# A change to a kernel

A Trainium2 kernel in raw Bass. Each change is traced through the code before it is run; then its result is given, and at the end why.

## The inputs

From the reference program:

~~~python
kernel_name = 'mk_conv_preact_d2_conv_nchw384_r2_e15f68'
~~~

The reference program's inputs, by name, type and shape:

~~~text
x: float32 [16, 192, 32, 32]
L0_conv_in_proj_w: float32 [844, 192]
L0_conv_conv_w: float32 [448, 1, 3, 3]
L0_conv_conv_b: float32 [448]
L0_conv_dt_bias: float32 [12]
L0_conv_A_log: float32 [12]
L0_conv_D: float32 [12]
L0_conv_norm_w: float32 [384]
L0_conv_norm_b: float32 [384]
L0_conv_out_proj_w: float32 [192, 384]
L1_conv_W_proj: float32 [416, 192]
L1_conv_b_proj: float32 [416]
L1_conv_A_log: float32 [192, 16]
L1_conv_D: float32 [192]
L1_conv_dt_bias: float32 [192]
L1_conv_W_out: float32 [192, 192]
L1_conv_b_out: float32 [192]
~~~

## The kernel

This version passes the check below. Parts that the changes do not touch are left out, as marked.

~~~python
from contextlib import ExitStack
import concourse.bass as bass
from concourse import mybir
ALU = mybir.AluOpType
ACT = mybir.ActivationFunctionType
F32 = mybir.dt.float32
BF16 = mybir.dt.bfloat16
AX_X = mybir.AxisListType.X
P = 128
B, C, H, W = 16, 192, 32, 32
L = H * W
Q = 128
NCH = L // Q
CB_ = C - P
GROUP = 6
GEPS = 1e-5
LEPS = 1e-5
DI = 384
NS = 32
NH = 12
HD = 32
XM = DI // P
CONVD = DI + 2 * NS
PROJ0 = 2 * DI + 2 * NS + NH
ZD = DI + NH
HPB = 4
NRB = NH // HPB
MASKED = -1e30
S1 = 16
PROJ1 = 2 * C + 2 * S1
BLK = 32
SG = P // BLK
NG = S1 // SG
NB = C // BLK
WB = P // BLK
HALF = L // 2
CPH = HALF // Q
HU = NG * NB
UNITS = 2 * HU
SLOTS = UNITS
FILLS = 9
FILL_AT = (4, 4, 5, 5, 6, 6, 6, 7, 7)
CONV_UNITS = ((0, 0), (0, 1), (1, 0), (1, 1), (3, 0), (2, 0), (2, 1))
NCONV = len(CONV_UNITS)
BC_UNIT = 4
CONV_AT = (9, 9, 10, 10, 11, 12, 12)
STORE_AT = ((0, 8), (1, 9), (3, 10), (2, 11))
STAGED_FILLS = (2, 4, 9, 6)
IM_AT = (10, 10, 11, 12, 12, 13, 13)
IM_SLOTS = 3
CONV_BANKS = (6, 7, 6, 7, 5, 6, 7)
PW = W + 1
NBLK = CONVD // BLK
IMROWS = 18
IML = IMROWS * PW
STAGE = (H + 2) * PW + 2
BSTAGE = IML + 2
def evacuated(u):
    return u - (u > BC_UNIT)
SSD_AT = 14
SSD_LAST = 9
PRE_AT = SSD_AT + 2 * (NCH - 1) + SSD_LAST
P1_AT = (4, 4, 5, 8, 9, 10)
END_AT = (37, 10)
END_STEPS = 4
COL_DB, COL_D, COL_BC = C, 2 * P, 2 * C
WCOLS = 2 * C + 2 * S1
PIECE = (0, 2)
MID = 1
P1_TILES = (("dA", 0), ("BC", 0), ("xA", 0), ("xdB", 0), ("xdB", 1), ("dA", 1), ("xA", 1), ("BC", 1))
K_BC, K_XA, K_MID, K_D2, K_X2 = 2, 3, 5, 6, 7
K_ALL = len(P1_TILES)
BC_STORE_AT, MID_STORE_AT, LAST_STORE_AT = 5, 6, 8
SLOTS_DU, DRING, WRING, HRING, CRING = 4, 3, 2, 3, 6
LEAD = 3
BATCH = 4
BATCHES = UNITS // BATCH
HALF_BATCHES = HU // BATCH
WIDE = NG * WB
WIDE_BATCHES = WIDE // BATCH
def unit(i):
    p = i % HU
    if p < WIDE:
        return p // WB, p % WB
    return (p - WIDE) // (NB - WB), WB + (p - WIDE) % (NB - WB)
def last_of_group(i0, g):
    return i0 + WIDE + (NB - WB) * (g + 1) - 1
def block_load(i):
    return i // HU * NB + unit(i)[1]
LOADS = 2 * NB
FIRST_USE = [min(i for i in range(UNITS) if block_load(i) == j) for j in range(LOADS)]
LAST_USE = [max(i for i in range(UNITS) if block_load(i) == j) for j in range(LOADS)]
class Signal:
    def __init__(self, sem, per_image):
        self.sem, self.per_image = sem, per_image
    def at(self, n, k):
        return n * self.per_image + k
class Steps:
    def __init__(self, eng, raised, n):
        self.eng, self.raised, self.n, self.done = eng, raised, n, 0
    def __call__(self, ins):
        self.done += 1
        ins.then_inc(self.raised.sem, 1)
        self.eng.wait_ge(self.raised.sem, self.raised.at(self.n, self.done))
def build(nc, scratch, x_d, inw_d, cw_d, cb_d, dtb_d, alog0_d, d0_d, nw_d, nb_d, outw_d,
          wp_d, bp_d, alog1_d, d1_d, dtb1_d, wo_d, bo_d, out_d):
    with ExitStack() as ctx:
        def sb(name, shape, dt=F32):
            return ctx.enter_context(nc.sbuf_tensor(name, shape, dt))
        def sem(name):
            return ctx.enter_context(nc.semaphore(name))
        def sig(name, per_image):
            return Signal(sem(name), per_image)
        bank = [ctx.enter_context(nc.psum_tensor(f"bank{i}", [P, 512], F32)) for i in range(8)]
        B_GATE, B_OUT, B_YSUM = 0, 1, 2
        B_XY, B_CBT, B_STATE = 3, 4, 5
        B_LAST = ((6, 7), (0, 1))
        FILL_BANKS = (3, 4, 5)
        B_CSUM = 3
        ROW_BANKS = (6, 6, 7)
        P1_BANKS = (3, 4, 5, 6, 7, 0, 5, 6)
        ident = sb("ident", [P, P])
        identb = sb("identb", [P, P], BF16)
        upper = sb("upper", [P, P])
        ones = sb("ones", [P, P])
        maskneg = sb("maskneg", [P, P], BF16)
        sel = sb("sel", [P, BLK])
        ga = sb("ga", [P, 43 * GROUP])
        gb = sb("gb", [P, 43 * GROUP])
        neghalf = sb("neghalf", [P, 2])
        wt0a = sb("wt0a", [P, PROJ0])
        wt0b = sb("wt0b", [P, PROJ0])
        wo0 = sb("wo0", [P, XM, 2 * P])
        wt1a = sb("wt1a", [P, WCOLS])
        wt1b = sb("wt1b", [P, WCOLS])
        wo1a = sb("wo1a", [P, C])
        wo1b = sb("wo1b", [P, C])
        diag1a = sb("diag1a", [P, P])
        diag1b = sb("diag1b", [P, P])
        cwx = sb("cwx", [3 * BLK, NBLK, 3])
        wcv = sb("wcv", [3 * BLK, NBLK * 3, BLK])
        cb = sb("cb", [P, XM + 1])
        dtb = sb("dtb", [P, NH])
        aneg0 = sb("aneg0", [P, NH])
        dcol = sb("dcol", [P, XM])
        diagd = sb("diagd", [P, XM, P])
        nwc = sb("nwc", [P, XM])
        nbc = sb("nbc", [P, XM])
        aneg1 = sb("aneg1", [P, NG * NB])
        d1c = sb("d1c", [P, 2])
        boc = sb("boc", [P, 2])
        xa = sb("xa", [P, L])
        xb = sb("xb", [CB_, L])
        xna = sb("xna", [P, L])
        xnb = sb("xnb", [P, L])
        st = sb("st", [P, 2, 2, 6])
        mv = sb("mv", [P, 2, 2])
        spare = sb("spare", [P, 1])
        gm = sb("gm", [P, 2])
        gd = sb("gd", [P, 2])
        gq = sb("gq", [P, 2])
        gv = sb("gv", [P, 2])
        gr = sb("gr", [P, 2])
        stage = [sb(f"stage{k}", [P, STAGE]) for k in range(2)]
        bcst = sb("bcst", [P, BSTAGE])
        xs = [sb(f"xs{m}", [P, L]) for m in range(XM)]
        bs = sb("bs", [P, L])
        cs_ = sb("cs_", [P, L])
        dtx = sb("dtx", [P, NCH, NH])
        dte = sb("dte", [P, NCH, NH])
        dtl = sb("dtl", [P, NCH, NH])
        dtu = sb("dtu", [P, NCH, NH])
        dt0 = sb("dt0", [P, NCH, NH])
        da0 = sb("da0", [P, NCH, NH])
        csum = sb("csum", [P, 2, NCH, NH])
        lndt = dtl
        ncs = sb("ncs", [P, NCH, NH])
        cexp = sb("cexp", [P, 2, NCH, NH])
        wend = sb("wend", [P, NCH, NH])
        cbt = sb("cbt", [P, 2, Q])
        state = sb("state", [P, DI])
        lst = sb("lst", [P, 2, 6])
        lmv = sb("lmv", [P, 2, 2])
        lve = sb("lve", [P, 2])
        lrs = sb("lrs", [P, 2])
        ssd = sb("ssd", [P, 2 * NH * Q + 2 * (DI + P) + 4 * 2 * DI])
        at = [0]
        def part(n):
            at[0] += n
            return ssd[:, at[0] - n:at[0]]
        att = part(2 * NH * Q).rearrange("p (a h q) -> p a h q", a=2, q=Q)
        xtok = part(2 * (DI + P)).rearrange("p (a d) -> p a d", a=2)
        xw = part(2 * DI).rearrange("p (a d) -> p a d", a=2)
        yint = part(2 * DI).rearrange("p (a d) -> p a d", a=2)
        y0 = part(2 * DI).rearrange("p (a d) -> p a d", a=2)
        yzt = part(2 * DI).rearrange("p (a m q) -> p a m q", a=2, q=Q)
        im = ssd[:, 0:IM_SLOTS * 4 * IML].rearrange("p (s k d) -> p s k d", k=4, d=IML)
        x1a = [sb(f"x1a{p}", [P, L]) for p in range(2)]
        x1b = [sb(f"x1b{p}", [CB_, L]) for p in range(2)]
        xcm = sb("xcm", [P, 3, HALF])
        bcrep = sb("bcrep", [P, NG, 2, HALF])
        delta = sb("delta", [P, 3, HALF])
        u1 = sb("u1", [P, 3, HALF])
        durep = sb("durep", [P, SLOTS_DU, 2, HALF])
        dec = sb("dec", [P, DRING, HALF])
        wr = sb("wr", [P, WRING, HALF])
        bcm = ssd[0:2 * S1, 12 * HALF:14 * HALF].rearrange("p (h t) -> p h t", h=2)
        kept = scratch.rearrange("a w c l -> a (w c l)").rearrange("a (h c k t) -> a h c k t", h=2, c=C, k=2)
        bc_d = nc.dram_tensor("bc_rows", (2, S1, 2, HALF), F32, kind="Internal").ap()
        staged_d = nc.dram_tensor("staged", (XM + 1, P, STAGE), F32, kind="Internal").ap()
        hst = sb("hst", [P, HRING, HALF])
        carry = sb("carry", [P, HU])
        hc = sb("hc", [P, CRING, HALF])
        y1a = sb("y1a", [P, HALF])
        y1b = sb("y1b", [P, HALF])
        attv = ssd[:, 0:2 * NH * Q]
        sp_e = attv[:, 0:3 * HALF].rearrange("p (c d) -> p c d", d=HALF)
        sp_l = attv[:, 3 * HALF:6 * HALF].rearrange("p (c d) -> p c d", d=HALF)
        s_const = sem("constants_made")
        s_pool = sem("pool_constants")
        s_wload = sem("weights_loaded")
        s_wps = sem("weight_transposed")
        s_wev = sem("weight_copied")
        s_prep = sem("weights_prepared")
        x_loaded = sig("x_loaded", 32)
        stats_ready = sig("stats_ready", 4)
        gmean_ps = sig("gmean_ps", 2)
        gdev_ready = sig("gdev_ready", 2)
        gvar_ps = sig("gvar_ps", 2)
        gve_ready = sig("gve_ready", 2)
        grstd_ready = sig("grstd_ready", 2)
        xn_ready = sig("xn_ready", 4)
        fill_ps = sig("fill_ps", FILLS)
        fill_copied = sig("fill_copied", FILLS)
        im_landed = [sig(f"im_landed{k}", 16 * 3 * len(range(k, NCONV, IM_SLOTS))) for k in range(IM_SLOTS)]
        staged_out = [sig(f"staged_out{m}", 16) for m in range(XM + 1)]
        conv_ps = sig("conv_ps", NCONV)
        conv_done = sig("conv_done", NCONV - 1)
        silu_done = sig("silu_done", 2 * XM + 4)
        dtx_ready = sig("dtx_ready", 1)
        dte_ready = sig("dte_ready", 1)
        dtl_ready = sig("dtl_ready", 1)
        da_ready = sig("da_ready", 1)
        cs_ps = sig("cs_ps", 1)
        csum_ready = sig("csum_ready", 1)
        lndt_ready = sig("lndt_ready", 1)
        ncs_ready = sig("ncs_ready", 1)
        cexp_ready = sig("cexp_ready", 1)
        wexp_ready = sig("wexp_ready", 1)
        wend_ready = sig("wend_ready", 1)
        xt_ps = sig("xt_ps", NCH)
        xt_copied = sig("xt_copied", NCH)
        cb_ps = sig("cb_ps", NCH)
        cbt_copied = sig("cbt_copied", NCH)
        row_ps = sig("row_ps", NCH * NRB)
        row_exp = sig("row_exp", NCH * NRB)
        att_ready = sig("att_ready", 2 * NCH)
        xw_ready = sig("xw_ready", NCH - 1)
        state_ps = sig("state_ps", NCH - 1)
        inter_ps = sig("inter_ps", NCH - 1)
        state_ready = sig("state_ready", NCH - 1)
        yint_ready = sig("yint_ready", NCH - 1)
        y_ps = sig("y_ps", NCH)
        y0_ready = sig("y0_ready", NCH)
        lve_ready = sig("lve_ready", NCH)
        lrs_ready = sig("lrs_ready", NCH)
        ynorm_ready = sig("ynorm_ready", NCH)
        yt_ps = sig("yt_ps", NCH)
        yt_made = sig("yt_made", NCH)
        z_ps = sig("z_ps", NCH)
        gated = sig("gated", NCH)
        o0_ps = sig("o0_ps", NCH)
        x1_ready = sig("x1_ready", 2 * NCH)
        p1_ps = sig("p1_ps", K_ALL)
        p1_copied = sig("p1_copied", K_ALL)
        spe_ready = sig("spe_ready", 3)
# ... lines 277 to 290 left out
        hc_ready = sig("hc_ready", UNITS)
        y_sum_ps = sig("y_sum_ps", BATCHES)
        y1_copied = sig("y1_copied", 4)
        x1_ps = sig("x1_ps", 4)
# ... lines 295 to 302 left out
        def bc(ap, shape):
            return ap.to_broadcast(shape)
        def chunk_at(s, stage):
            c, odd = divmod(s - SSD_AT - stage, 2)
            return c if not odd and 0 <= c < NCH else -1
        def passes(eng, run):
            run(-1, 1, False, False, True)
            run(0, 0, True, False, True)
            with eng.Fori(0, (B - 2) // 2) as i:
                run(2 * i + 1, 1, True, True, True)
                run(2 * i + 2, 0, True, True, True)
            run(B - 1, 1, True, True, False)
            run(B, 0, False, True, False)
# ... lines 316 to 355 left out
            def load(dst, src):
                sp.dma_start(dst, src, allow_slow_non_contiguous=True).then_inc(s_wload, 16)
                n[0] += 1
            def load_x(k):
                sp.dma_start(xa[:, :], x_d[k, 0:P, :]).then_inc(x_loaded.sem, 16)
                sp.dma_start(xb[:, :], x_d[k, P:C, :]).then_inc(x_loaded.sem, 16)
# ... lines 362 to 399 left out
            def keep(par, which, src, piece, done):
                if piece == MID:
                    for h in range(2):
                        sp.dma_start(kept[par, h, P:C, which, :],
                                     src[h * CB_:(h + 1) * CB_, MID, :]).then_inc(done.sem, 16)
                else:
                    h = piece // 2
                    sp.dma_start(kept[par, h, 0:P, which, :], src[:, piece, :]).then_inc(done.sem, 16)
            def keep_rows(h):
                for w in range(2):
                    sp.dma_start(bc_d[h, :, w, :], bcm[w * S1:(w + 1) * S1, h, :]).then_inc(kept_bc.sem, 16)
            def read_block(j, par):
                hf, k = divmod(j, NB)
                src = kept[par, hf, k * BLK:(k + 1) * BLK, :, :].rearrange("d k t -> d (k t)").unsqueeze(0)
                dst = durep[:, j % SLOTS_DU, :, :].rearrange("p k t -> p (k t)")
                sp.dma_start(dst, bc(src, [SG, BLK, 2 * HALF])).then_inc(du_read[j % SLOTS_DU].sem, 16)
            def read_rows(hf, g):
                src = bc_d[hf, SG * g:SG * (g + 1), :, :].rearrange("n w t -> n (w t)").unsqueeze(1)
                dst = bcrep[:, g, :, :].rearrange("p w t -> p (w t)")
                sp.dma_start(dst, bc(src, [SG, BLK, 2 * HALF])).then_inc(bc_read[g].sem, 16)
# ... lines 420 to 452 left out
            def store_staged(n, m):
                sp.wait_ge(fill_copied.sem, fill_copied.at(n, STAGED_FILLS[m]))
                src, w = (stage[m % 2], STAGE) if m < XM else (bcst, BSTAGE)
                sp.dma_start(staged_d[m, :, 0:w], src[:, :]).then_inc(staged_out[m].sem, 16)
# ... lines 457 to 517 left out
        def _(pool):
            done = [0]
            def made_before(ins):
                done[0] += 1
                ins.then_inc(s_pool, 1)
                pool.wait_ge(s_pool, done[0])
# ... lines 524 to 558 left out
            def group_rstd(n, g):
                pool.wait_ge(gve_ready.sem, gve_ready.at(n, g + 1))
                nc.gpsimd.tensor_tensor(gr[:, :], gv[:, :], neghalf[:, :], ALU.pow).then_inc(grstd_ready.sem, 1)
            def scaled_x(n, c):
                pool.wait_ge(xt_copied.sem, xt_copied.at(n, c + 1))
                if c == 0:
                    pool.wait_ge(wend_ready.sem, wend_ready.at(n, 1))
                if c >= 2:
                    pool.wait_ge(state_ps.sem, state_ps.at(n, c - 1))
                nc.gpsimd.tensor_tensor(xw[:, c % 2, :].rearrange("p (h d) -> p h d", d=HD),
                                        xtok[:, c % 2, 0:DI].rearrange("p (h d) -> p h d", d=HD),
                                        bc(wend[:, c, :].unsqueeze(2), [P, NH, HD]), ALU.mult).then_inc(xw_ready.sem, 1)
            def attention(n, c, h0, h1):
                pool.wait_ge(row_exp.sem, row_exp.at(n, NRB * c + h1 // HPB))
                pool.wait_ge(cbt_copied.sem, cbt_copied.at(n, c + 1))
                a = att[:, c % 2, h0:h1, :]
                nc.gpsimd.tensor_tensor(a, a, bc(cbt[:, c % 2, :].unsqueeze(1), [P, h1 - h0, Q]),
                                        ALU.mult).then_inc(att_ready.sem, 1)
            def layer_rstd(n, c):
                pool.wait_ge(lve_ready.sem, lve_ready.at(n, c + 1))
                nc.gpsimd.tensor_tensor(lrs[:, c % 2:c % 2 + 1], lve[:, c % 2:c % 2 + 1], neghalf[:, 0:1],
                                        ALU.pow).then_inc(lrs_ready.sem, 1)
# ... lines 581 to 596 left out
            def second_half(n, s, par):
                for piece in (MID, 2):
                    if s == piece + 1:
                        pool.wait_ge(delta_ready.sem, delta_ready.at(n, piece + 1))
                        pool.wait_ge(p1_copied.sem, p1_copied.at(n, (K_MID, K_X2)[piece - 1]))
                        nc.gpsimd.tensor_tensor(u1[:, piece, :], delta[:, piece, :], xcm[:, piece, :], ALU.mult).then_inc(u1_later.sem, 1)
            def states_by_c(n, i, prev):
                hf, (g, k) = i // HU, unit(i)
                pool.wait_ge(scanned.sem, scanned.at(n, i + 1))
                if k == 0:
                    pool.wait_ge(bc_read[g].sem, bc_read[g].at(n, 16 * (hf + 1)))
                if i == last_of_group(0, 0):
                    pool.wait_ge(kept_bc.sem, kept_bc.at(n, 16 * 4))
                if i >= CRING or prev:
                    pool.wait_ge(y_sum_ps.sem, y_sum_ps.at(n, (i - CRING) // BATCH + 1))
                nc.gpsimd.tensor_tensor(hc[:, i % CRING, :], hst[:, i % HRING, :], bcrep[:, g, 1, :],
                                        ALU.mult).then_inc(hc_ready.sem, 1)
            def run(b, par, scan, end, first):
                for s in range(SLOTS if scan or first else 2):
                    if s < 2:
                        if end:
                            states_by_c(b - 1, UNITS - 2 + s, False)
                    elif scan:
                        states_by_c(b, s - 2, end)
                    if scan:
                        second_half(b, s, par)
                    if first:
                        first_block(b + 1, s)
            passes(pool, run)
        @block.scalar
        def _(act):
# ... lines 628 to 638 left out
            def staged(t, r0):
                return t[:, r0 * PW + 1:r0 * PW + 1 + 16 * PW].rearrange("p (r w) -> p r w", w=PW)[:, :, 0:W]
            def copy_conv(n, u):
                m, h = CONV_UNITS[u]
                act.wait_ge(conv_ps.sem, conv_ps.at(n, u + 1))
                nc.scalar.activation(xs[m][:, h * HALF:(h + 1) * HALF], bank[CONV_BANKS[u]][:, :], ACT.Identity,
                                     bias=cb[:, m:m + 1]).then_inc(conv_done.sem, 1)
# ... lines 646 to 662 left out
            def exp_rows(n, c, r):
                act.wait_ge(row_ps.sem, row_ps.at(n, NRB * c + r + 1))
                if r == 0 and c == 0:
                    act.wait_ge(ncs_ready.sem, ncs_ready.at(n, 1))
                if r == 0 and c >= 2:
                    act.wait_ge(y_ps.sem, y_ps.at(n, c - 1))
                for k in range(HPB):
                    h = HPB * r + k
                    ins = nc.scalar.activation(att[:, c % 2, h, :], bank[ROW_BANKS[r]][:, k * Q:(k + 1) * Q], ACT.Exp,
                                               bias=ncs[:, c, h:h + 1])
                ins.then_inc(row_exp.sem, 1)
# ... lines 674 to 752 left out
            def softplus_parts(n, h, step):
                cc = slice(h, h + 1)
                act.wait_ge(p1_copied.sem, p1_copied.at(n, (1, K_MID, K_D2)[h]))
                act.wait_ge(y_ps.sem, y_ps.at(n, NCH))
                step(nc.scalar.activation(sp_e[:, cc, :], delta[:, cc, :], ACT.Abs))
                nc.scalar.activation(sp_e[:, cc, :], sp_e[:, cc, :], ACT.Exp, scale=-1.0).then_inc(spe_ready.sem, 1)
                act.wait_ge(spe_ready.sem, spe_ready.at(n, h + 1))
                nc.scalar.activation(sp_l[:, cc, :], sp_e[:, cc, :], ACT.Ln, bias=1.0).then_inc(spl_ready.sem, 1)
            def second_half(n, s, par, step):
                if s == 0:
                    softplus_parts(n, MID, step)
                for k in range(K_MID, K_ALL):
                    if s == k - K_MID:
                        copy_projected(n, k, False)
                if s == 1:
                    softplus_parts(n, 2, step)
            def decay(n, i, prev):
                (g, k), j = unit(i), block_load(i)
                if i == FIRST_USE[j]:
                    read = du_read[j % SLOTS_DU]
                    act.wait_ge(read.sem, read.at(n, 16 * (j // SLOTS_DU + 1)))
                if i >= DRING or prev:
                    act.wait_ge(scanned.sem, scanned.at(n, i - DRING + 1))
                nc.scalar.activation(dec[:, i % DRING, :], durep[:, j % SLOTS_DU, 0, :], ACT.Exp,
                                     scale=aneg1[:, g * NB + k:g * NB + k + 1]).then_inc(decay_ready.sem, 1)
            def copy_wide(n, hf):
                act.wait_ge(y_sum_ps.sem, y_sum_ps.at(n, HALF_BATCHES * hf + WIDE_BATCHES))
                nc.scalar.copy(y1a[:, :], bank[B_YSUM][:, :]).then_inc(y1_copied.sem, 1)
            def copy_rest(n, hf):
                r = slice(hf * CB_, (hf + 1) * CB_)
                act.wait_ge(y_sum_ps.sem, y_sum_ps.at(n, HALF_BATCHES * (hf + 1)))
                nc.scalar.copy(y1b[r, :], bank[B_YSUM][r, :]).then_inc(y1_copied.sem, 1)
            def finish(n, s, h, par):
                j = s - END_AT[h]
                t = slice(h * HALF, (h + 1) * HALF)
                if j == 1:
                    act.wait_ge(o1_ps.sem, o1_ps.at(n, 2 * h + 1))
                    nc.scalar.activation(x1a[par][:, t], bank[B_LAST[h][0]][:, :], ACT.Identity,
                                         bias=boc[:, 0:1]).then_inc(out_ready.sem, 1)
                if j == 3:
                    act.wait_ge(o1_ps.sem, o1_ps.at(n, 2 * h + 2))
                    nc.scalar.activation(x1b[par][:, t], bank[B_LAST[h][1]][0:CB_, :], ACT.Identity,
                                         bias=boc[0:CB_, 1:2]).then_inc(out_ready.sem, 1)
            def run(b, par, scan, end, first):
                step = Steps(act, act_steps, b + 1)
                mid_step = Steps(act, act_mid_steps, b)
                for s in range(SLOTS if scan or first else END_AT[1] + END_STEPS):
                    if scan:
                        decay(b, s, end)
                    if scan:
                        second_half(b, s, par, mid_step)
                    if first:
                        first_block(b + 1, s, step, 1 - par, scan, end)
                    if scan:
                        if 2 <= s < HU + 2:
                            act.wait_ge(scanned.sem, scanned.at(b, s - 1))
                            nc.scalar.copy(carry[:, s - 2:s - 1], hst[:, (s - 2) % HRING, HALF - 1:HALF]).then_inc(carried.sem, 1)
                        for hf in range(2):
                            if s == hf * HU + BATCH * WIDE_BATCHES + 2:
                                copy_wide(b, hf)
                        if s == HU + 2:
                            copy_rest(b, 0)
                    if end:
                        if s == 2:
                            copy_rest(b - 1, 1)
                        finish(b - 1, s, 1, 1 - par)
                    if scan:
                        finish(b, s, 0, par)
                    if first:
                        silu(b + 1, s)
                assert not first or step.done == ACT_STEPS, step.done
# ... lines 824 to 841 left out
            def channel_stats(t, k, n, h):
                return nc.vector.bn_stats(st[0:n, k, h, :], t[:, h * HALF:(h + 1) * HALF])
            def channel_moments():
                nc.vector.memset(spare[:, :], 0.0)
                nc.vector.bn_aggr(mv[:, 0, :], st[:, 0, :, :].rearrange("p a s -> p (a s)")).then_inc(stats_ready.sem, 1)
                nc.vector.bn_aggr(mv[0:CB_, 1, :], st[0:CB_, 1, :, :].rearrange("p a s -> p (a s)")).then_inc(stats_ready.sem, 1)
            def group_deviation(n, g, step):
                dve.wait_ge(gmean_ps.sem, gmean_ps.at(n, g + 1))
                step(nc.vector.tensor_scalar(gm[:, :], bank[3][:, 0:2], 1.0 / GROUP, None, ALU.mult))
                step(nc.vector.tensor_tensor(gd[:, :], mv[:, :, 0], gm[:, :], ALU.subtract))
                step(nc.vector.tensor_tensor(gd[:, :], gd[:, :], gd[:, :], ALU.mult))
                nc.vector.tensor_tensor(gq[:, :], gd[:, :], mv[:, :, 1], ALU.add).then_inc(gdev_ready.sem, 1)
            def group_variance(n, g):
                dve.wait_ge(gvar_ps.sem, gvar_ps.at(n, g + 1))
                nc.vector.tensor_scalar(gv[:, :], bank[4][:, 0:2], 1.0 / GROUP, GEPS, ALU.mult, ALU.add).then_inc(gve_ready.sem, 1)
            def normalise_groups(n, g, ta, tb):
                dve.wait_ge(grstd_ready.sem, grstd_ready.at(n, g + 1))
                nc.vector.tensor_scalar(xna[:, :], ta, gm[:, 0:1], gr[:, 0:1], ALU.subtract, ALU.mult).then_inc(xn_ready.sem, 1)
                nc.vector.tensor_scalar(xnb[0:CB_, :], tb, gm[0:CB_, 1:2], gr[0:CB_, 1:2],
                                        ALU.subtract, ALU.mult).then_inc(xn_ready.sem, 1)
            def softplus(v, e, l, u, out, step):
                step(nc.vector.tensor_scalar(u, e, 1.0, None, ALU.add))
                step(nc.vector.scalar_tensor_tensor(u, u, -1.0, e, ALU.add, ALU.subtract))
                step(nc.vector.tensor_tensor(u, l, u, ALU.subtract))
                return nc.vector.scalar_tensor_tensor(out, v, 0.0, u, ALU.max, ALU.add)
            def carry_state(n, c, step):
                sv = state[0:NS, :].rearrange("p (h d) -> p h d", d=HD)
                dve.wait_ge(state_ps.sem, state_ps.at(n, c + 1))
                if c == 0:
                    nc.vector.tensor_copy(state[0:NS, :], bank[B_STATE][0:NS, 0:DI]).then_inc(state_ready.sem, 1)
                    return
                step(nc.vector.tensor_tensor(sv, sv, bc(cexp[0:NS, 1, c, :].unsqueeze(2), [NS, NH, HD]), ALU.mult))
                nc.vector.tensor_tensor(state[0:NS, :], state[0:NS, :], bank[B_STATE][0:NS, 0:DI], ALU.add).then_inc(state_ready.sem, 1)
            def from_state(n, c):
                dve.wait_ge(inter_ps.sem, inter_ps.at(n, c))
                nc.vector.tensor_tensor(yint[:, c % 2, :].rearrange("p (h d) -> p h d", d=HD),
                                        bank[B_STATE][:, 0:DI].rearrange("p (h d) -> p h d", d=HD),
                                        bc(cexp[:, 0, c, :].unsqueeze(2), [P, NH, HD]), ALU.mult).then_inc(yint_ready.sem, 1)
# ... lines 880 to 894 left out
            def normalise(n, c):
                dve.wait_ge(lrs_ready.sem, lrs_ready.at(n, c + 1))
                nc.vector.tensor_scalar(y0[:, c % 2, :], y0[:, c % 2, :], lmv[:, c % 2, 0:1], lrs[:, c % 2:c % 2 + 1],
                                        ALU.subtract, ALU.mult).then_inc(ynorm_ready.sem, 1)
            def gate(n, c):
                dve.wait_ge(yt_made.sem, yt_made.at(n, c + 1))
                dve.wait_ge(z_ps.sem, z_ps.at(n, c + 1))
                yz = yzt[:, c % 2, :, :].rearrange("p m q -> p (m q)")
                nc.vector.tensor_tensor(yz, yz, bank[B_GATE][:, 0:DI], ALU.mult).then_inc(gated.sem, 1)
            def residual(n, c, par):
                dve.wait_ge(o0_ps.sem, o0_ps.at(n, c + 1))
                t = slice(c * Q, (c + 1) * Q)
                nc.vector.tensor_tensor(x1a[par][:, t], bank[B_OUT][:, 0:Q], xa[:, t], ALU.add).then_inc(x1_ready.sem, 1)
                nc.vector.tensor_tensor(x1b[par][:, t], bank[B_OUT][0:CB_, Q:2 * Q], xb[:, t], ALU.add).then_inc(x1_ready.sem, 1)
# ... lines 909 to 986 left out
            def softplus_piece(n, h, step):
                cc = slice(h, h + 1)
                dve.wait_ge(spl_ready.sem, spl_ready.at(n, h + 1))
                d = delta[:, cc, :]
                softplus(d, sp_e[:, cc, :], sp_l[:, cc, :], u1[:, cc, :], d, step).then_inc(delta_ready.sem, 1)
# ... lines 992 to 1005 left out
            def scan_unit(n, i, prev):
                hf, g = i // HU, i % HU
                dve.wait_ge(decay_ready.sem, decay_ready.at(n, i + 1))
                dve.wait_ge(w_made.sem, w_made.at(n, i + 1))
                if i >= HRING or prev:
                    dve.wait_ge(hc_ready.sem, hc_ready.at(n, i - HRING + 1))
                    if HRING <= i < HU + HRING:
                        dve.wait_ge(carried.sem, carried.at(n, i - HRING + 1))
                if hf:
                    dve.wait_ge(carried.sem, carried.at(n, g + 1))
                nc.vector.tensor_tensor_scan(hst[:, i % HRING, :], dec[:, i % DRING, :], wr[:, i % WRING, :],
                                             carry[:, g:g + 1] if hf else 0.0, ALU.mult, ALU.add).then_inc(scanned.sem, 1)
            def run(b, par, scan, end, first):
                step = Steps(dve, dve_steps, b + 1)
                mid_step = Steps(dve, dve_mid_steps, b)
                for s in range(SLOTS if scan or first else END_AT[1] + END_STEPS):
                    if first:
                        first_block_soon(b + 1, s, step, 1 - par, scan, end)
                    if s == 0:
                        if end:
                            scan_unit(b - 1, UNITS - 1, False)
                    elif scan:
                        scan_unit(b, s - 1, end)
                    if scan:
                        inputs(b, s, end)
                        for piece in (MID, 2):
                            if s == piece:
                                softplus_piece(b, piece, mid_step)
                    if first:
                        first_block_later(b + 1, s, step, 1 - par, end)
                assert not first or step.done == DVE_STEPS, step.done
            passes(dve, run)
        @block.tensor
        def _(pe):
# ... lines 1040 to 1047 left out
            def mm(out, lhsT, rhs, start, stop):
                return nc.tensor.matmul(out, lhsT, rhs, start=start, stop=stop, skip_group_check=True)
            def group_sum(out, stats):
                for m in range(2):
                    mm(out[:, m:m + 1], ga[:, m * P:(m + 1) * P], stats[0], True, False)
                    ins = mm(out[:, m:m + 1], gb[:, m * P:(m + 1) * P], stats[1], False, True)
                return ins
            def group_means(n, g):
                pe.wait_ge(stats_ready.sem, stats_ready.at(n, 2 * g + 2))
                group_sum(bank[3], (mv[:, 0, 0:1], mv[:, 1, 0:1])).then_inc(gmean_ps.sem, 1)
            def group_variances(n, g):
                pe.wait_ge(gdev_ready.sem, gdev_ready.at(n, g + 1))
                group_sum(bank[4], (gq[:, 0:1], gq[:, 1:2])).then_inc(gvar_ps.sem, 1)
# ... lines 1061 to 1086 left out
                m, h = CONV_UNITS[u]
                slot = u % IM_SLOTS
                if u == BC_UNIT:
                    pe.wait_ge(fill_copied.sem, fill_copied.at(n, FILLS))
                elif u >= 2:
                    pe.wait_ge(conv_done.sem, conv_done.at(n, evacuated(u) - 1))
                if u in (1, 3):
                    m2 = {1: XM, 3: 2}[u]
                    pe.wait_ge(staged_out[m2].sem, staged_out[m2].at(n, 16))
                pe.wait_ge(im_landed[slot].sem, im_landed[slot].at(n, 16 * 3 * (u // IM_SLOTS + 1)))
                for y in range(3):
                    for k in range(4):
                        blk = 4 * m + k if m < XM else 4 * XM + k % 2
                        v = im[0:3 * BLK, slot, k, y * PW:y * PW + 16 * PW].rearrange("p (r w) -> p r w", w=PW)[:, :, 0:W]
                        o = bank[CONV_BANKS[u]][k * BLK:(k + 1) * BLK, :].rearrange("p (r w) -> p r w", w=W)
                        ins = mm(o, wcv[:, 3 * blk + y, :], v, y == 0, y == 2)
                ins.then_inc(conv_ps.sem, 1)
            def rows(n, c, r):
                ps = bank[ROW_BANKS[r]]
                for k in range(HPB):
                    h = HPB * r + k
                    nc.tensor.matmul(ps[:, k * Q:(k + 1) * Q], bc(csum[:, 0, c, h:h + 1], [P, P]), ident[:, :],
                                     start=(k == 0), stop=False, is_transpose=True, skip_group_check=True)
                mm(ps[:, :].rearrange("p (h q) -> p h q", q=Q), identb[:, :],
                   bc(maskneg[:, :].unsqueeze(1), [P, HPB, Q]), False, True).then_inc(row_ps.sem, 1)
            def transposed_x(n, c):
                t = slice(c * Q, (c + 1) * Q)
                if c == CPH:
                    pe.wait_ge(silu_done.sem, silu_done.at(n, 2 * XM + 4))
                if c >= 2:
                    pe.wait_ge(y0_ready.sem, y0_ready.at(n, c - 1))
                for m in range(XM):
                    nc.tensor.transpose(bank[B_XY][:, m * P:(m + 1) * P], xs[m][:, t], ident[:, :])
                nc.tensor.transpose(bank[B_XY][:, DI:DI + P], bs[:, t], ident[:, :]).then_inc(xt_ps.sem, 1)
            def b_by_c(n, c):
                t = slice(c * Q, (c + 1) * Q)
                if c >= 1:
                    pe.wait_ge(cbt_copied.sem, cbt_copied.at(n, c))
                if c >= 3:
                    pe.wait_ge(yt_made.sem, yt_made.at(n, c - 2))
                mm(bank[B_CBT][:, 0:Q], bs[:, t], cs_[:, t], True, True).then_inc(cb_ps.sem, 1)
            def own_state(n, c):
                pe.wait_ge(xw_ready.sem, xw_ready.at(n, c + 1))
                if c >= 1:
                    pe.wait_ge(yint_ready.sem, yint_ready.at(n, c))
                mm(bank[B_STATE][:, 0:DI], xtok[:, c % 2, DI:DI + P], xw[:, c % 2, :], True, True).then_inc(state_ps.sem, 1)
            def from_state(n, c):
                pe.wait_ge(state_ready.sem, state_ready.at(n, c))
                mm(bank[B_STATE][:, 0:DI], cs_[:, c * Q:(c + 1) * Q], state[:, :], True, True).then_inc(inter_ps.sem, 1)
            def chunk_output(n, c):
                t = slice(c * Q, (c + 1) * Q)
                if c < NCH - 1:
                    pe.wait_ge(xt_copied.sem, xt_copied.at(n, c + 2))
                else:
                    pe.wait_ge(y0_ready.sem, y0_ready.at(n, c))
                for m in range(XM):
                    mm(bank[B_XY][:, m * P:(m + 1) * P], xs[m][:, t], diagd[:, m, :], m == 0, False)
                pe.wait_ge(att_ready.sem, att_ready.at(n, 2 * (c + 1)))
                for h in range(NH):
                    ins = mm(bank[B_XY][:, h * HD:(h + 1) * HD], att[:, c % 2, h, :],
                             xtok[:, c % 2, h * HD:(h + 1) * HD], False, h == NH - 1)
                ins.then_inc(y_ps.sem, 1)
            def transposed_y(n, c):
                pe.wait_ge(ynorm_ready.sem, ynorm_ready.at(n, c + 1))
                if c + 2 < NCH:
                    pe.wait_ge(cbt_copied.sem, cbt_copied.at(n, c + 3))
                else:
                    pe.wait_ge(yt_made.sem, yt_made.at(n, c))
                for m in range(XM):
                    ins = nc.tensor.transpose(bank[B_CBT][:, (m + 1) * Q:(m + 2) * Q],
                                              y0[:, c % 2, m * P:(m + 1) * P], ident[:, :])
                ins.then_inc(yt_ps.sem, 1)
            def gate(n, c):
                t = slice(c * Q, (c + 1) * Q)
                if c >= 1:
                    pe.wait_ge(gated.sem, gated.at(n, c))
                for m in range(XM):
                    o = bank[B_GATE][:, m * Q:(m + 1) * Q]
                    mm(o, wt0a[:, m * P:(m + 1) * P], xna[:, t], True, False)
                    ins = mm(o, wt0b[:, m * P:(m + 1) * P], xnb[:, t], False, True)
                ins.then_inc(z_ps.sem, 1)
            def projected(n, c):
                pe.wait_ge(gated.sem, gated.at(n, c + 1))
                if c >= 1:
                    pe.wait_ge(x1_ready.sem, x1_ready.at(n, 2 * c))
                for m in range(2):
                    for j in range(XM):
                        ins = mm(bank[B_OUT][:, m * Q:(m + 1) * Q], wo0[:, j, m * P:(m + 1) * P], yzt[:, c % 2, j, :],
                                 j == 0, j == XM - 1)
                ins.then_inc(o0_ps.sem, 1)
            def first_block(n, s, again):
                if s == 1:
                    if again is not None:
                        pe.wait_ge(p1_copied.sem, p1_copied.at(n - 1, K_MID))
                    group_means(n, 0)
                if s == 2:
                    group_variances(n, 0)
                for k, at in enumerate(FILL_AT):
                    if s == at:
                        if k == 0 and again is not None:
                            pe.wait_ge(p1_copied.sem, p1_copied.at(n - 1, K_ALL))
                        fill(n, k)
                for u, at in enumerate(CONV_AT):
                    if s == at:
                        conv(n, u)
                if s == 11:
                    pe.wait_ge(da_ready.sem, da_ready.at(n, 1))
                    pe.wait_ge(fill_copied.sem, fill_copied.at(n, FILLS))
                    w = NCH * NH
                    mm(bank[B_CSUM][:, 0:w], upper[:, :], da0[:, :, :].rearrange("p c h -> p (c h)"), True, True)
                    mm(bank[B_CSUM][:, w:2 * w], ones[:, :], da0[:, :, :].rearrange("p c h -> p (c h)"), True, True).then_inc(cs_ps.sem, 1)
                c = chunk_at(s, 0)
                if c >= 0:
                    if c == 0:
                        pe.wait_ge(silu_done.sem, silu_done.at(n, XM + 4))
                        pe.wait_ge(csum_ready.sem, csum_ready.at(n, 1))
                        pe.wait_ge(conv_done.sem, conv_done.at(n, NCONV - 1))
                    b_by_c(n, c)
                    if c >= 1:
                        pe.wait_ge(row_exp.sem, row_exp.at(n, NRB * c - 1))
                    rows(n, c, 0)
                for stage, job in ((2, own_state), (6, gate), (8, projected), (0, transposed_x)):
                    c = chunk_at(s, stage)
                    if c >= 0 and (stage != 2 or c < NCH - 1):
                        job(n, c)
                c = chunk_at(s, 1)
                if c >= 0:
                    if c >= 1:
                        from_state(n, c)
                    pe.wait_ge(row_exp.sem, row_exp.at(n, NRB * c + 1))
                    rows(n, c, 1)
                for stage, job in ((3, chunk_output), (5, transposed_y)):
                    if chunk_at(s, stage) >= 0:
                        job(n, chunk_at(s, stage))
                if c >= 0:
                    if c >= 1:
                        pe.wait_ge(row_exp.sem, row_exp.at(n, NRB * c))
                    rows(n, c, 2)
                if s == PRE_AT + 1:
                    group_means(n, 1)
                if s == PRE_AT + 2:
                    group_variances(n, 1)
                for k in range(len(P1_AT)):
                    if s == PRE_AT + P1_AT[k]:
                        if k == 0:
                            pe.wait_ge(xn_ready.sem, xn_ready.at(n, 4))
                        if k == 3 and again is not None:
                            pe.wait_ge(out_ready.sem, out_ready.at(n - 1, 2))
                        project(n, k)
            def project(n, k):
                what, h = P1_TILES[k]
                o = bank[P1_BANKS[k]]
                c0, w = {"xA": (0, P), "xdB": (P, P), "dA": (COL_D, P), "BC": (COL_BC, 2 * S1)}[what]
                t = slice(h * HALF, (h + 1) * HALF)
                mm(o[0:w, :], wt1a[:, c0:c0 + w], xna[:, t], True, False)
                mm(o[0:w, :], wt1b[:, c0:c0 + w], xnb[:, t], False, True).then_inc(p1_ps.sem, 1)
            def second_half(n, s):
                if s == 0:
                    pe.wait_ge(p1_copied.sem, p1_copied.at(n, K_XA))
                    project(n, K_D2)
                if s == 1:
                    pe.wait_ge(p1_copied.sem, p1_copied.at(n, K_MID - 1))
                    project(n, K_X2)
            def start_rest(n, hf):
                r = slice(hf * CB_, (hf + 1) * CB_)
                pe.wait_ge(y1_copied.sem, y1_copied.at(n, 2 * hf + 1))
                pe.wait_ge(p1_copied.sem, p1_copied.at(n, K_MID))
                mm(bank[B_YSUM][r, :], diag1b[:, r], xcm[:, MID, :], True, False)
            def sum_states(n, k, prev):
                hf, kk = k // HALF_BATCHES, k % HALF_BATCHES
                if kk == 0:
                    if hf or prev:
                        pe.wait_ge(y1_copied.sem, y1_copied.at(n, 2 * hf))
                    pe.wait_ge(p1_copied.sem, p1_copied.at(n, (K_XA, K_X2)[hf]))
                    mm(bank[B_YSUM][:, :], diag1a[:, :], xcm[:, PIECE[hf], :], True, False)
                pe.wait_ge(hc_ready.sem, hc_ready.at(n, BATCH * (k + 1)))
                for i in range(BATCH * k, BATCH * (k + 1)):
                    g, blk = unit(i)
                    r0 = BLK * blk if blk < WB else hf * CB_ + BLK * (blk - WB)
                    ins = mm(bank[B_YSUM][r0:r0 + BLK, :], sel[:, :], hc[:, i % CRING, :], False, g == NG - 1)
                ins.then_inc(y_sum_ps.sem, 1)
            def finish(n, s, h, par):
                j = s - END_AT[h]
                if not 0 <= j < END_STEPS:
                    return
                r = slice(h * CB_, (h + 1) * CB_)
                t = slice(h * HALF, (h + 1) * HALF)
                m, late = divmod(j, 2)
                w, x1 = (P, CB_)[m], (x1a, x1b)[m]
                c = slice(m * P, m * P + w)
                o = bank[B_LAST[h][m]][0:w, :]
                if not late:
                    mm(o, ident[0:w, 0:w], x1[par][:, t], True, False).then_inc(x1_ps.sem, 1)
                else:
                    pe.wait_ge(x1_ps.sem, x1_ps.at(n, 2 * h + m + 1))
                    pe.wait_ge(y1_copied.sem, y1_copied.at(n, 2 * (h + 1)))
                    mm(o, wo1a[:, c], y1a[:, :], False, False)
                    mm(o, wo1b[r, c], y1b[r, :], False, True).then_inc(o1_ps.sem, 1)
            def run(b, par, scan, end, first):
                for s in range(SLOTS if scan or first else END_AT[1] + END_STEPS):
                    if s == 2:
                        if end:
                            sum_states(b - 1, BATCHES - 1, False)
                    elif scan and s > 2 and (s - 2) % BATCH == 0:
                        sum_states(b, (s - 2) // BATCH - 1, end)
                    for hf in range(2):
                        if scan and s == hf * HU + WIDE + 3:
                            start_rest(b, hf)
                    if end:
                        if scan and s == END_AT[1]:
                            pe.wait_ge(p1_copied.sem, p1_copied.at(b, K_ALL))
                        finish(b - 1, s, 1, 1 - par)
                        if s == SSD_AT + 5:
                            pe.wait_ge(out_ready.sem, out_ready.at(b - 1, 4))
                    if scan:
                        if first and s == END_AT[0]:
                            pe.wait_ge(row_exp.sem, row_exp.at(b + 1, NRB * NCH))
                        finish(b, s, 0, par)
                        second_half(b, s)
                    if first:
                        first_block(b + 1, s, end if scan else None)
            passes(pe, run)
EXP_LN = "natural_log_exp_and_others"
NLOADS = 63
PREPS = 9
DVE_STEPS = 39
ACT_STEPS = 2
DVE_MID_STEPS = 6
ACT_MID_STEPS = 2
FILL_TILES = {0: (0, 0), 1: (0, 1), 2: (1, 0), 3: (1, 1), 7: (2, 0), 8: (2, 1)}
SILU_AT = (13, 19)
TINY = 1.1754944e-38
_INS = [("x", (B, C, L)), ("L0_conv_in_proj_w", (PROJ0, C)), ("L0_conv_conv_w", (CONVD, 9)),
        ("L0_conv_conv_b", (CONVD,)), ("L0_conv_dt_bias", (NH,)), ("L0_conv_A_log", (NH,)),
        ("L0_conv_D", (NH,)), ("L0_conv_norm_w", (DI,)), ("L0_conv_norm_b", (DI,)),
        ("L0_conv_out_proj_w", (C, DI)), ("L1_conv_W_proj", (PROJ1, C)), ("L1_conv_b_proj", (PROJ1,)),
        ("L1_conv_A_log", (C, S1)), ("L1_conv_D", (C,)), ("L1_conv_dt_bias", (C,)),
        ("L1_conv_W_out", (C, C)), ("L1_conv_b_out", (C,))]
def kernel(**inputs):
    import numpy as _np
    import concourse.bacc as _bacc
    from concourse import mybir as _mybir
    from concourse.bass_utils import run_bass_kernel_spmd as _run
    nc = _bacc.Bacc("TRN2", target_bir_lowering=False, num_devices=1)
    arrays, args = {}, []
    for name, shape in _INS:
        a = _np.ascontiguousarray(inputs[name]).reshape(shape)
        arrays[f"in_{name}_dram"] = a
        args.append(nc.dram_tensor(f"in_{name}_dram", shape, _mybir.dt.from_np(a.dtype), kind="ExternalInput").ap())
    args.append(nc.dram_tensor("out_0_dram", (B, C, L), _mybir.dt.float32, kind="ExternalOutput").ap())
    scratch = nc.dram_tensor("scratch", (2, 2, C, L), _mybir.dt.float32, kind="Internal").ap()
    build(nc, scratch, *args)
    r = _run(nc, [arrays], core_ids=[0])
    return r.results[0]["out_0_dram"].reshape(B, C, H, W)
~~~

## The check

Each version is built for the chip and then run in the instruction-level simulator with its race detector on. The run must end, and the outputs must be finite and agree with the reference within bounds. A version can fail by a data race, a semaphore race, a deadlock, NaN or inf, wrong values, a read of memory that it has not written, or a refusal by the build. The simulator fills memory that was never written with NaN and refuses most reads of bytes that still belong to an earlier tile. The race detector takes semaphore waits and drains, with what follows from them, as order. Queue order serves between TensorE's matmuls and transposes, except in the row-tile case below; on another engine it does not order a compute instruction's write after an earlier compute instruction's read, whatever the distance. It also counts as data races, when nothing orders them, two engines on one PSUM bank and 32-partition quadrant, reads included; two matmuls from different row tiles of one tiling mode into one bank and quadrant; and two Pool instructions in which different Q7 cores both read or both write the same 16 partitions, the cores being counted from each operand's start partition. A wait on an engine's compute instruction covers its earlier compute instructions. Most reads of SBUF or PSUM bytes last written under another tensor's name are refused, padding included.

## Change 1, to the kernel above

~~~diff
--- before.py
+++ after.py
@@ -73,7 +73,7 @@
 BC_STORE_AT, MID_STORE_AT, LAST_STORE_AT = 5, 6, 8
 SLOTS_DU, DRING, WRING, HRING, CRING = 4, 3, 2, 3, 6
 LEAD = 3
-BATCH = 4
+BATCH = 2
 BATCHES = UNITS // BATCH
 HALF_BATCHES = HU // BATCH
 WIDE = NG * WB
@@ -1284,9 +1284,9 @@
                     mm(o, wo1b[r, c], y1b[r, :], False, True).then_inc(o1_ps.sem, 1)
             def run(b, par, scan, end, first):
                 for s in range(SLOTS if scan or first else END_AT[1] + END_STEPS):
-                    if s == 2:
+                    if s in (0, BATCH):
                         if end:
-                            sum_states(b - 1, BATCHES - 1, False)
+                            sum_states(b - 1, BATCHES - 2 + s // BATCH, False)
                     elif scan and s > 2 and (s - 2) % BATCH == 0:
                         sum_states(b, (s - 2) // BATCH - 1, end)
                     for hf in range(2):
~~~

### Trace

1. The hunks.
 - `BATCH = 4` becomes 2. It feeds `BATCHES`, `HALF_BATCHES`, `WIDE_BATCHES`, the per-image count of `y_sum_ps`, the `hc` ring wait on Pool, and waits on ScalarE.
 - In TensorE's `run`, the tail batch is issued at `s in (0, BATCH)` with index `BATCHES - 2 + s // BATCH`. It touches bank 2 (`B_YSUM`), `hc`, `hc_ready` and `y_sum_ps`.

2. Derived numbers. HU = 24 and UNITS = 48, so BATCHES goes 12 to 24, HALF_BATCHES 6 to 12 and WIDE_BATCHES 4 to 8. All divisions are exact: WIDE = 16 is eight batches and 24 is twelve. `y_sum_ps = sig("y_sum_ps", BATCHES)` follows, reaching 384 over 16 images, below `hc_ready`'s 768.

3. Is every batch issued exactly once and in order? With `s > 2 and (s - 2) % BATCH == 0`, s = 4 gives k = 0, s = 6 gives k = 1, s = 28 gives k = 12, and s = 46 gives k = 21. In the next pass s = 0 gives 22 and s = 2 gives 23. Pass 0 has `end` false and skips both; the final `run(B, ...)` walks s = 0..13 and issues both. Increments per image are 24, matching the constant.

4. Are the `hc` values there, and can the wait be met? Batch k waits `hc_ready.at(n, 2(k+1))`. Pool makes unit i at step i+2, so batch 0 at s = 4 needs Pool step 3, and batch 22 at s = 0 needs unit 45 from step 47 of the previous pass. Batch 23 needs unit 47 from Pool step 1. The lag is one Pool step, the same lag the old s = 6 batch had, but it now applies at every even step.

5. Can that extra blocking close a cycle? For s = 4, unit 1 is scanned at VectorE step 2, and Pool multiplies it before its own step-3 `second_half`. The printed work before it uses nothing from TensorE later than `project` at steps 0 and 1 and the group sum at 1, all already issued. At s = 44, VectorE step 42 precedes the scan of unit 43 only by one step, and TensorE has already issued the projections at 41 and 42. At s = 0, the `project` calls for tiles 0..4 were issued at 41, 42, 45, 46, 47. The printed lines show no dependence on a later TensorE step; bodies of `first_block_soon`, `first_block_later` and `inputs` are left out.

6. Ring reuse in `hc`, six slots. Unit 6 waits for (6-6)//2+1 = 1: batch 0 held units 0 and 1, covering slot 0. Unit 7 also waits for 1, and unit 8 for 2. Unit 47 waits for 41//2+1 = 21, so batches 0..20, covering unit 41. Across images, unit 0 waits at -6//2+1 = -2, that is 22 batches of the previous image, covering unit 42 in batch 21. Unit 2 gets -1, covering unit 44; unit 5 gets 0, covering unit 47. Floor division handles the negatives exactly.

7. Does the ScalarE copy see complete sums? `copy_wide` is at s = 18 and 42, since `BATCH * WIDE_BATCHES` stays 16. It waits for 8, or 20: units 0..15 of the half. TensorE issues batch 7 at s = 18 and batch 19 at s = 42. `copy_rest` waits 12 or 24, with TensorE issuing batch 11 at s = 26 and batch 23 at the next s = 2. Both steps match ScalarE's.

8. Could a narrow batch write bank 2 before the wide copy reads it? `start_rest` runs at s = 19 and 43 and waits `y1_copied` 2*hf+1. The first narrow batch was at s = 22 and is now at s = 20, still later; second half: s = 44 after 43. Its `start=True` clears only the two quadrants used by narrow rows, and the Trainium skill says matmuls complete in program order. Batch 12, moved from s = 30 to 28, has kk = 0 and waits `y1_copied` 2 (after `copy_rest`) and `p1_copied` K_X2.

9. Next image's batch 0, now at s = 4, waits `y1_copied.at(n, 0)`, supplied by `copy_rest(b - 1, 1)` at ScalarE s = 2, fed by batch 23 at TensorE s = 2. The chain runs forward. The `prev` argument False is harmless because batches 22 and 23 have kk = 10 and 11.

10. Operands are unchanged: the same 48 matmuls, the same row tiles and order within bank 2, only more increments. The riskiest access is the earlier narrow write to bank 2 at s = 20, closed by the `y1_copied` wait in `start_rest`. A pass is the forecast; remaining doubt lies in hidden users of `y_sum_ps`.

Verdict before the run: it passes the check (chance of passing: 92 in 100).

### Result

The version passed the check. It also gave the right result on a Trainium2 chip.

## Why change 1 passed

A near version deadlocked:

~~~text
DeadlockException: Deadlock detected!
simulate(): machine quiescent with 6 timeline(s) still parked — deadlock:
  Core 0: ACT waits for PE, PE waits for ACT.
  The program has branches, so an instruction said to be still to come may never run.
  Core 0: ACT is stuck at I-3371 (TensorCopy, kernel.py:784): y_sum_ps (Sem184) is 23 and must be >= 24. PE I-9896 (Matmult, kernel.py:1049) adds 1 on each pass of its loop, and PE is stuck in that loop at I-9909; 69 more instructions would add to it.
[cut]
~~~

From that version to this one:

~~~diff
--- before.py
+++ after.py
@@ -1285,7 +1285,7 @@
             def run(b, par, scan, end, first):
                 for s in range(SLOTS if scan or first else END_AT[1] + END_STEPS):
-                    if s == 2:
+                    if s in (0, BATCH):
                         if end:
-                            sum_states(b - 1, BATCHES - 1, False)
+                            sum_states(b - 1, BATCHES - 2 + s // BATCH, False)
                     elif scan and s > 2 and (s - 2) % BATCH == 0:
                         sum_states(b, (s - 2) // BATCH - 1, end)
~~~

With `BATCH = 2` an image has 48 // 2 = 24 batches, and `copy_rest` for the second half waits for `HALF_BATCHES * (hf + 1)` = 24. The main pass issues `sum_states` at s = 4, 6, ..., 46, which are k = 0..21. Two batches remain for the next pass, and `if s in (0, BATCH)` with `BATCHES - 2 + s // BATCH` issues 22 at s = 0 and 23 at s = 2.

The near version kept `if s == 2` with `BATCHES - 1`. Batch 22 was never issued and only 23 increments came. The message says this: `y_sum_ps` is 23 and must be >= 24, with ScalarE stuck on a TensorCopy, likely the `nc.scalar.copy` of `copy_rest(b - 1, 1)`. TensorE likely waits in batch 0 of the next image for `y1_copied.at(n, 0)`, which that copy raises; the message does not name that wait.

In the kernel before the change, s = 6, ..., 46 issued k = 0..10 and s = 2 issued 11, so one tail batch was enough for 12.

The rule comes from the code: the increments issued per image must equal the waited count. The earlier narrow batch at s = 20 is held by `start_rest`, which waits for `y1_copied` after `copy_wide`. The version also gave the right result on the chip.

The trace in hindsight. The forecast was right. Step 3 decided it: 22 batches in the main pass and two in the tail make 24, in order.

Step 5 has two false statements. "VectorE step 42 precedes the scan of unit 43 only by one step": `scan_unit(b, s - 1)` puts unit 43 at step 44, two steps later, and batch 20 at s = 44 needs only units 40 and 41. "tiles 0..4 were issued at 41, 42, 45, 46, 47": `P1_AT` has six entries, so tiles 0..5 were issued, two of them at 41. Neither changes the verdict.

Step 5 left the bodies of `first_block_soon`, `first_block_later` and `inputs` open; the pass settles that doubt, and the one in step 10 about hidden users of `y_sum_ps`.

To carry over. When a batch size shrinks in a software-pipelined loop, list the batch indices issued in the main pass and in the tail carried into the next pass, and compare their number with the count that the consumers wait for.
